# A change to a kernel

A Trainium2 kernel in raw Bass. Each change is traced through the code before it is run; then its result is given, and at the end why.

## The inputs

From the reference program:

~~~python
kernel_name = 'mk_vit_tower_cls_d1_tok_img256_r4_ca5121'
~~~

The reference program's inputs, by name, type and shape:

~~~text
x: float32 [128, 64, 64, 3]
cls_tok: float32 [1, 1, 64]
L0_tok_fc0_w: float32 [3, 32]
L0_tok_fc0_b: float32 [32]
L0_tok_sw0: float32 [32, 32, 20, 20]
L0_tok_cw0: float32 [32, 32]
L0_tok_cb0: float32 [32]
L0_tok_sw1: float32 [32, 32, 20, 20]
L0_tok_cw1: float32 [32, 32]
L0_tok_cb1: float32 [32]
L0_tok_sw2: float32 [32, 32, 20, 20]
L0_tok_cw2: float32 [32, 32]
L0_tok_cb2: float32 [32]
L0_tok_sw3: float32 [32, 32, 20, 20]
L0_tok_cw3: float32 [32, 32]
L0_tok_cb3: float32 [32]
L0_tok_fc1_w: float32 [32, 64]
L0_tok_fc1_b: float32 [64]
L0_tok_fc2_w: float32 [64, 1]
L0_tok_fc2_b: float32 [1]
L0_attn_in_w: float32 [64, 64]
L0_attn_in_b: float32 [64]
L0_attn_ln_g: float32 [64]
L0_attn_ln_b: float32 [64]
L0_attn_inproj_w: float32 [256, 64]
L0_attn_conv_w: float32 [128, 4]
L0_attn_conv_b: float32 [128]
L0_attn_xproj_w: float32 [48, 128]
L0_attn_dtproj_w: float32 [128, 16]
L0_attn_dtproj_b: float32 [128]
L0_attn_A_log: float32 [128, 16]
L0_attn_Dp: float32 [128]
L0_attn_outproj_w: float32 [64, 128]
L0_attn_out_w: float32 [64, 64]
L0_attn_out_b: float32 [64]
L0_attn_oln_g: float32 [64]
L0_attn_oln_b: float32 [64]
L0_ffn_gate_w: float32 [64, 16]
L0_ffn_gate_b: float32 [16]
L0_ffn_w1: float32 [16, 64, 128]
L0_ffn_b1: float32 [16, 128]
L0_ffn_w2: float32 [16, 128, 64]
L0_ffn_b2: float32 [16, 64]
L0_ffn_gamma: float32 [64]
L0_ffn_beta: float32 [64]
~~~

## The kernel

This version passes the check below. Parts that the changes do not touch are left out, as marked.

~~~python
import numpy as np
from contextlib import ExitStack
import concourse.bass as bass
from concourse import mybir
F32 = mybir.dt.float32
ACT = mybir.ActivationFunctionType
ALU = mybir.AluOpType
P = 128
B, H, W, CH, CIN = 128, 64, 64, 32, 3
M = 20
KR = 2 * M
CHUNK = 16
GI = 4
NG = CHUNK // GI
NCHUNK = B // CHUNK
LAYERS = 4
NB = 8
BC = 512
J = 4
KG = M // J
GX = NB * BC
DFT_N = 96
MIX_N = 96
MIX_K = 5
SK = M * 2 * CHUNK
FC1 = 64
def dft_constants():
    k, n = np.arange(M), np.arange(H)
    ang = 2 * np.pi * np.outer(n, k) / H
    cos, sin = np.cos(ang), np.sin(ang)
    fwd_w = np.zeros((P, DFT_N))
    fwd_re, fwd_im = np.zeros((P, DFT_N)), np.zeros((P, DFT_N))
    inv_h = np.zeros((P, P))
    inv_w = np.zeros((P, P))
    a = np.where(k == 0, 1.0, 2.0)
    for b in range(2):
        n0, k0 = 64 * b, KR * b
        fwd_w[n0:n0 + 64, k0:k0 + M] = cos / 8
        fwd_w[n0:n0 + 64, k0 + M:k0 + KR] = -sin / 8
        fwd_re[n0:n0 + 64, k0:k0 + KR:2] = cos / 8
        fwd_re[n0:n0 + 64, k0 + 1:k0 + KR:2] = -sin / 8
        fwd_im[n0:n0 + 64, k0:k0 + KR:2] = sin / 8
        fwd_im[n0:n0 + 64, k0 + 1:k0 + KR:2] = cos / 8
        inv_h[k0:k0 + KR:2, n0:n0 + 64] = cos.T / 8
        inv_h[k0 + 1:k0 + KR:2, n0:n0 + 64] = -sin.T / 8
        inv_w[k0:k0 + M, n0:n0 + 64] = (a * cos / 8).T
        inv_w[k0 + M:k0 + KR, n0:n0 + 64] = (-a * sin / 8).T
    return np.concatenate([fwd_w, fwd_re, fwd_im, inv_h, inv_w, np.eye(P)], 1).astype(np.float32)
def fno_program(nc, t, nchunk=NCHUNK):
    ctx = ExitStack()
    with ctx:
        def sb(name, shape):
            return ctx.enter_context(nc.sbuf_tensor(name, shape, F32))
        def sem(name):
            return ctx.enter_context(nc.semaphore(name))
        consts = sb("dft_consts", [P, 3 * DFT_N + 3 * P])
        fwd_w = consts[:, 0:DFT_N]
        fwd_h = [consts[:, DFT_N:2 * DFT_N], consts[:, 2 * DFT_N:3 * DFT_N]]
        inv_h = consts[:, 3 * DFT_N:3 * DFT_N + P]
        inv_w = consts[:, 3 * DFT_N + P:3 * DFT_N + 2 * P]
        ident = consts[:, 3 * DFT_N + 2 * P:3 * DFT_N + 3 * P]
        fc0_rhs = sb("fc0_rhs", [P, CH * 16])
        pw_rhs = sb("pw_rhs", [P, LAYERS, CH * J])
        dc_bias = sb("dc_bias", [CH, LAYERS, 2 * CHUNK])
# ... lines 65 to 68 left out
        fc2_bias = sb("fc2_bias", [P, 1])
        coords = sb("coords", [P, 2, NB * P])
        mix_w = sb("mix_w", [P, KG * M, P])
        S = sb("S", [P, 2, KG, CHUNK, M, 2])
        D = sb("D", [P, CH, 2 * KR])
        V = sb("V", [P, P, CH])
        x_T = sb("x_T", [P, CH, P])
        x_X = sb("x_X", [P, NG, GX])
        Y = sb("Y", [P, 2 * KR, CH])
        y_flat = Y[:, :, :].rearrange("p k c -> p (k c)")
        rows_out = y_flat[:, 0:NG * BC].rearrange("p (g n) -> p g n", g=NG)
        N_G1 = 8
        g1 = x_T[:, :, :].rearrange("p c n -> p (c n)").rearrange("p (a n) -> p a n", a=N_G1)
        ev = [ctx.enter_context(nc.psum_tensor(f"ev{i}", [P, BC], F32)) for i in range(4)]
        ga = [ctx.enter_context(nc.psum_tensor(f"ga{i}", [P, BC], F32)) for i in range(3)]
        fc2_ps = ctx.enter_context(nc.psum_tensor("fc2_ps", [P, BC], F32))
        N_EV, N_GA = len(ev), len(ga)
        cleared = sem("cleared")
        const_in = sem("const_in")
        bias_ready = sem("bias_ready")
        coords_in = [sem(f"coords_in{i}") for i in range(2)]
        mixw_in = sem("mixw_in")
        ev_ready = sem("ev_ready")
        ev_taken = sem("ev_taken")
        ga_ready = sem("ga_ready")
        ga_taken = sem("ga_taken")
        g1_used = sem("g1_used")
        rows_ready = sem("rows_ready")
        stored = sem("stored")
        TURN_D, INV_T, TURN_X, FWD_W, FWD_H, MIX_T = 5, 8, 8, 8, 2, KG * M // MIX_K
        TURN_V = TURN_S = TURN_X // 2
        EV_FIRST = NG * (TURN_V + FWD_W + FWD_H)
        EV_MID = MIX_T + NG * (TURN_D + INV_T + TURN_V + FWD_W + FWD_H)
        EV_LAST = MIX_T + NG * (TURN_D + INV_T + TURN_V)
        EV_CHUNK = EV_FIRST + (LAYERS - 1) * EV_MID + EV_LAST
        GA_MID = NG * (NB + TURN_S)
        G1_T = 16
        GA_LAST = NG * (NB + TURN_S + G1_T)
        GA_CHUNK = LAYERS * GA_MID + GA_LAST
        def phases(eng, run):
            def chunk_phases(chunk):
                ev_c, ga_c = chunk * EV_CHUNK, chunk * GA_CHUNK
                run("first", chunk, ev_c, ga_c, None)
                with eng.Fori(0, LAYERS - 1) as layer:
                    run("mid", chunk, ev_c + layer * EV_MID + EV_FIRST, ga_c + layer * GA_MID + GA_MID, layer)
                run("last", chunk, ev_c + (EV_FIRST + (LAYERS - 1) * EV_MID), ga_c + LAYERS * GA_MID, LAYERS - 1)
            with eng.Fori(0, nchunk) as chunk:
                chunk_phases(chunk)
        zeroed = [fc0_rhs[:, :], pw_rhs[:, :, :].rearrange("p a b -> p (a b)"),
                  fc2_lhs[:, :, :].rearrange("p a b -> p (a b)"),
                  mix_w[:, :, :].rearrange("p a b -> p (a b)"), D[:, :, :].rearrange("p a b -> p (a b)"),
                  V[:, :, :].rearrange("p a b -> p (a b)"),
# ... lines 121 to 123 left out
        def _(pool):
            for tile in zeroed:
                pool.memset(tile, 0.0).then_inc(cleared, 1)
            pool.memset(coords[:, :, :].rearrange("p a b -> p (a b)"), 1.0).then_inc(cleared, 1)
        once = [(consts[:, :], t["dft"])]
        for h in range(16):
# ... lines 130 to 132 left out
        for l in range(LAYERS):
            for q in range(J):
                once.append((pw_rhs[CH * q:CH * q + CH, l, CH * q:CH * q + CH], t["cw"][l]))
# ... lines 136 to 144 left out
        def _(sp):
            sp.wait_ge(cleared, len(zeroed) + 1)
            sp.nop().then_inc(stored, 16)
            def load_coords(chunk, g):
                sp.dma_start(coords[0:48, g % 2, :], t["coords"][bass.ds(chunk * NG + g, 1), :, :]
                             .rearrange("a p n -> (a p) n")).then_inc(coords_in[g % 2], 16)
            def load_mix(l):
                for j in range(J):
                    sp.dma_start(mix_w[CH * j:CH * j + CH, :, CH * j:CH * j + CH], t["sw"][l * J + j])\
                        .then_inc(mixw_in, 16)
            for g in range(2):
                load_coords(0, g)
            with nc.allow_non_contiguous_dma(reason="small weights, once"):
                for dst, src in once:
                    sp.dma_start(dst, src).then_inc(const_in, 16)
            load_mix(0)
            def chunk_loads(chunk, more):
                for g in range(2, NG):
                    sp.wait_ge(ga_taken, chunk * GA_CHUNK + (g - 2) * (NB + TURN_S) + NB + 1)
                    load_coords(chunk, g)
                if more:
                    for g in range(2):
                        sp.wait_ge(ga_taken, chunk * GA_CHUNK + (g + 2) * (NB + TURN_S) + NB + 1)
                        load_coords(chunk + 1, g)
                for l in range(1, LAYERS):
                    sp.wait_ge(ev_taken, chunk * EV_CHUNK + EV_FIRST + (l - 1) * EV_MID + MIX_T + 1)
                    load_mix(l)
                if more:
                    sp.wait_ge(ev_taken, chunk * EV_CHUNK + EV_FIRST + (LAYERS - 1) * EV_MID + MIX_T + 1)
                    load_mix(0)
                for g in range(NG):
                    sp.wait_ge(rows_ready, chunk * NG + g + 2)
                    rows = t["maps"][bass.ds(chunk * NG + g, 1), :, :].rearrange("a p n -> (a p n)")
                    rows = rows.rearrange("(b i q j w) -> j i q b w", b=2, i=NB, q=4, j=J)
                    for q in range(J):
                        sp.dma_start(rows[q], rows_out[CH * q:CH * q + NB, g, :]
                                     .rearrange("i (q b w) -> i q b w", q=4, b=2)).then_inc(stored, 16)
            if nchunk > 1:
                with sp.Fori(0, nchunk - 1) as chunk:
                    chunk_loads(chunk, True)
            chunk_loads(nchunk - 1, False)
            sp.wait_ge(stored, 16 * J * nchunk * NG + 16)
        @block.tensor
        def _(pe):
            pe.nop().then_inc(g1_used, 1)
            pe.nop().then_inc(g1_used, 1)
            pe.wait_ge(const_in, 16 * len(once))
            pe.wait_ge(bias_ready, 1)
            def run(kind, chunk, ev0, ga0, layer):
                n = {"ev": 0, "ga": 0}
                def ev_tile():
                    i = n["ev"]
                    pe.wait_ge(ev_taken, ev0 + max(i - N_EV + 1, 0) + 1)
                    n["ev"] += 1
                    return ev[i % N_EV]
                def ga_tile():
                    i = n["ga"]
                    pe.wait_ge(ga_taken, ga0 + max(i - N_GA + 1, 0) + 1)
                    n["ga"] += 1
                    return ga[i % N_GA]
                def mix():
                    if kind == "last":
                        pe.wait_ge(mixw_in, (chunk * LAYERS + LAYERS) * (16 * J))
                    else:
                        pe.wait_ge(mixw_in, (chunk * LAYERS + layer + 1) * (16 * J))
                    for i in range(MIX_T):
                        ps = ev_tile()
                        kg, k0 = i // (M // MIX_K), i % (M // MIX_K) * MIX_K
                        for k in range(MIX_K):
                            k1 = min(k0 + k, M - MIX_N // (2 * CHUNK))
                            out = ps[:, MIX_N * k:MIX_N * k + MIX_N]
                            dc = i == 0 and k == 0
                            last = pe.matmul(out, mix_w[:, kg * M + k0 + k, :],
                                             S[:, 0, kg, :, k1:k1 + MIX_N // (2 * CHUNK), :]
                                             .rearrange("p b k r -> p k b r"),
                                             start=True, stop=not dc)
                            if dc:
                                last = pe.matmul(out[:, 0:2 * CHUNK], ident[0:CH, :], dc_bias[:, bass.ds(layer, 1), :]
                                                 .rearrange("p a b -> p (a b)"), start=False, stop=True)
                        last.then_inc(ev_ready, 1)
                def turn_d(g):
                    for i in range(TURN_D):
                        ps = ev_tile()
                        for s in range(4):
                            u = 4 * i + s
                            b_hi, r, kg = u // (2 * KG), (u // KG) % 2, u % KG
                            b0 = g * GI + 2 * b_hi
                            rows = S[:, r, kg, b0:b0 + 2, :, :].rearrange("p b k r -> p (b k r)")
                            last = pe.transpose(ps[0:2 * KR, P * s:P * s + P], rows, ident)
                        last.then_inc(ev_ready, 1)
                def inverse_h(d_at):
                    pe.wait_ge(ev_taken, ev0 + d_at + 1)
                    for i in range(INV_T):
                        ps = ev_tile()
                        for s in range(4):
                            last = pe.matmul(ps[0:2 * KR, P * s:P * s + P], D[:, 4 * i + s, :], inv_h,
                                             start=True, stop=True)
                        last.then_inc(ev_ready, 1)
                    return n["ev"]
                def project_coords(g):
                    pe.wait_ge(coords_in[g % 2], (chunk * (NG // 2) + g // 2 + 1) * 16)
                    for i in range(NB):
                        ps = ga_tile()
                        pe.matmul(ps[:, :], coords[:, g % 2, P * i:P * i + P], fc0_rhs[:, :],
                                  start=True, stop=True).then_inc(ga_ready, 1)
                def inverse_w_and_pointwise(g, v_at):
                    pe.wait_ge(ev_taken, ev0 + v_at + 1)
                    for i in range(NB):
                        ps = ga_tile()
                        v = V[:, 16 * i:16 * i + 16, :].rearrange("p n c -> p (n c)")
                        pe.matmul(ps[:, :], inv_w, v, start=True, stop=False)
                        for q in range(4):
                            col = (4 * i + q) * P
                            last = pe.matmul(ps[:, P * q:P * q + P], x_X[:, g, col:col + P],
                                             pw_rhs[:, bass.ds(layer, 1), :].rearrange("p a n -> p (a n)"),
                                             start=False, stop=q == 3)
                        last.then_inc(ga_ready, 1)
                def turn_x(g):
                    written = n["ga"] - NB
                    for i in range(TURN_X):
                        pe.wait_ge(ga_taken, ga0 + written + i + 2)
                        ps = ga_tile() if i % 2 else ev_tile()
                        for q in range(4):
                            col = (4 * i + q) * P
                            last = pe.transpose(ps[:, P * q:P * q + P], x_X[:, g, col:col + P], ident)
                        last.then_inc(ga_ready if i % 2 else ev_ready, 1)
                    return n["ev"]
                def forward_w():
                    for i in range(FWD_W):
                        ps = ev_tile()
                        for s in range(4):
                            c = 4 * i + s
                            last = pe.matmul(ps[:, DFT_N * s:DFT_N * s + DFT_N],
                                             x_T[:, c, :], fwd_w, start=True, stop=True)
                        last.then_inc(ev_ready, 1)
                    return n["ev"]
                def forward_h(y_at):
                    pe.wait_ge(ev_taken, ev0 + y_at + 1)
                    for b_hi in range(FWD_H):
                        ps = ev_tile()
                        for kg in range(KG):
                            for r in range(2):
                                k0 = KR * b_hi + M * r + J * kg
                                last = pe.matmul(ps[:, DFT_N * kg:DFT_N * kg + DFT_N],
                                                 Y[:, k0:k0 + J, :].rearrange("p j c -> p (j c)"), fwd_h[r],
                                                 start=r == 0, stop=r == 1)
                        last.then_inc(ev_ready, 1)
                def head(g, x_at):
                    ga_base = n["ga"]
                    def fc2(i):
                        pe.wait_ge(ga_taken, ga0 + ga_base + J * i + J + 1)
                        if i == 0:
                            pe.wait_ge(rows_ready, chunk * NG + g + 1)
                        for q in range(J):
                            last = pe.matmul(fc2_ps[CH * q:CH * q + CH, :], fc2_lhs[:, i, :],
                                             g1[:, (J * i + q) % N_G1, :], start=i == 0, stop=i == NB // 2 - 1)
                        last.then_inc(g1_used, 1)
                    for i in range(NB // 2):
                        pe.wait_ge(ev_taken, ev0 + x_at - TURN_V + i + 2)
                        pe.wait_ge(ga_taken, ga0 + ga_base - TURN_S + i + 2)
                        for q in range(J):
                            ps = ga_tile()
                            r = CH * q
                            for half in range(2):
                                col = BC * (2 * i + half)
                                last = pe.matmul(ps[FC1 * half:FC1 * half + FC1, :], fc1_w[r:r + CH, :],
                                                 x_X[r:r + CH, g, col:col + BC], start=True, stop=True)
                            last.then_inc(ga_ready, 1)
                        if i >= 1:
                            fc2(i - 1)
                    fc2(NB // 2 - 1)
# ... lines 316 to 341 left out
        def _(dve):
# ... lines 343 to 349 left out
            def run(kind, chunk, ev0, ga0, layer):
                n = {"ev": 0}
                def ev_tile():
                    i = n["ev"]
                    dve.wait_ge(ev_ready, ev0 + i + 1)
                    n["ev"] += 1
                    return ev[i % N_EV]
                def take(dst, src):
                    dve.tensor_copy(dst, src).then_inc(ev_taken, 1)
                def mix():
                    for i in range(MIX_T):
                        ps = ev_tile()
                        kg, k0 = i // (M // MIX_K), i % (M // MIX_K) * MIX_K
                        z = ps[:, 0:MIX_K * MIX_N].rearrange("p (k n b r) -> p k n b r", k=MIX_K, r=2, b=CHUNK)
                        s = S[:, :, kg, :, k0:k0 + MIX_K, :].rearrange("p s b k r -> p s k b r")
                        own = [min(k0 + k, M - MIX_N // (2 * CHUNK)) for k in range(MIX_K)]
                        own = [k0 + k - own[k] for k in range(MIX_K)]
                        runs = [(0, MIX_K, 0)] if own[-1] == 0 else \
                            [(0, MIX_K - 2, 0), (MIX_K - 2, MIX_K - 1, 1), (MIX_K - 1, MIX_K, 2)]
                        for a, e, n_own in runs:
                            zz, ss = z[:, a:e, n_own], s[:, :, a:e]
                            dve.tensor_scalar(ss[:, 1, :, :, 1], zz[:, :, :, 0], -1.0, None, ALU.mult)
                            dve.tensor_copy(ss[:, 1, :, :, 0], zz[:, :, :, 1])
                            ins = dve.tensor_copy(ss[:, 0], zz)
                        ins.then_inc(ev_taken, 1)
                def turn_d():
                    for i in range(TURN_D):
                        take(D[0:2 * KR, :, 16 * i:16 * i + 16],
                             ev_tile()[0:2 * KR, :].rearrange("p (k c) -> p c k", c=CH))
                def inverse_h():
                    for i in range(INV_T):
                        take(V[0:2 * KR, :, 4 * i:4 * i + 4], ev_tile()[0:2 * KR, :].rearrange("p (c n) -> p n c", n=P))
                def turn_x(g):
                    for i in range(0, TURN_X, 2):
                        take(x_X[:, g, BC * i:BC * i + BC], ev_tile()[:, :])
                def forward_w():
                    for i in range(FWD_W):
                        ps = ev_tile()
                        take(Y[:, :, 4 * i:4 * i + 4],
                             ps[:, 0:4 * DFT_N].rearrange("p (c k) -> p k c", k=DFT_N)[:, 0:2 * KR, :])
                def forward_h(g):
                    for b_hi in range(FWD_H):
                        ps = ev_tile()
                        b0 = g * GI + 2 * b_hi
                        take(S[:, 0, :, b0:b0 + 2, :, :].rearrange("p g b k r -> p g (b k r)"),
                             ps[:, 0:KG * DFT_N].rearrange("p (g n) -> p g n", n=DFT_N)[:, :, 0:2 * KR])
                def maps(g):
                    dve.wait_ge(g1_used, chunk * (NG * J) + J * (g + 1) + 2)
                    dve.tensor_scalar(rows_out[:, g, :], fc2_ps[:, :], fc2_bias[:, :], None, ALU.add)\
                        .then_inc(rows_ready, 1)
                if kind != "first":
# ... lines 401 to 420 left out
        def _(act):
            act.wait_ge(const_in, 16 * len(once))
            act.nop().then_inc(ga_taken, 1)
            def run(kind, chunk, ev0, ga0, layer):
                n = 0
                for g in range(NG):
                    for i in range(NB):
                        act.wait_ge(ga_ready, ga0 + n + 1)
                        f = ACT.Copy if kind == "first" else ACT.Gelu
                        x_new = act.activation(x_X[:, g, BC * i:BC * i + BC], ga[n % N_GA][:, :], f)
                        if kind != "last":
                            x_new = act.activation(x_T[:, :, 16 * i:16 * i + 16],
                                                   ga[n % N_GA][:, :].rearrange("p (n c) -> p c n", c=CH), f)
                        x_new.then_inc(ga_taken, 1)
                        n += 1
                    for i in range(1, TURN_X, 2):
                        act.wait_ge(ga_ready, ga0 + n + 1)
                        act.activation(x_X[:, g, BC * i:BC * i + BC], ga[n % N_GA][:, :], ACT.Copy)\
                            .then_inc(ga_taken, 1)
                        n += 1
                    if kind == "last":
                        for m in range(G1_T):
                            act.wait_ge(ga_ready, ga0 + n + 1)
                            act.wait_ge(g1_used, chunk * (NG * J) + J * g + m // J + 1)
                            act.activation(g1[:, m % N_G1, :], ga[n % N_GA][:, :], ACT.Gelu, bias=fc1_bias[:, :])\
                                .then_inc(ga_taken, 1)
                            n += 1
            phases(act, run)
DM, DI, DS, DTR, DC, WS = 64, 128, 16, 16, 4, 32
SEQ = H + 1
BLK = 2048
NBLK = B * H // BLK
TAIL = B
NTOK = B * SEQ
SUB = 1024
NE, FF = 16, 128
EPS = 1e-5
BF16 = mybir.dt.bfloat16
U32 = mybir.dt.uint32
def token_program(nc, t):
    ctx = ExitStack()
    with ctx:
        def sb(name, shape, dt=F32):
            return ctx.enter_context(nc.sbuf_tensor(name, shape, dt))
        padded = []
        def wide(name, cols):
            tile = sb(name, [P, cols])
            padded.append(tile[:, :])
            return tile, tile[0:DM, :]
        table = {}
        def sem(name, per_block=0):
            table[name] = (ctx.enter_context(nc.semaphore(name)), per_block)
            return name
# ... lines 474 to 482 left out
        def column(name, n, src):
            return load(name, [n, 1], src.rearrange("(p a) -> p a", a=1))
        ident = load("t_ident", [P, P], t["dft"][:, 3 * DFT_N + 2 * P:3 * DFT_N + 3 * P])
# ... lines 486 to 498 left out
        A = load("A", [DI, DS], t["A_log"])
# ... lines 500 to 514 left out
        h0_all, h0 = wide("h0", BLK)
# ... lines 516 to 541 left out
        psA = ctx.enter_context(nc.psum_tensor("psA", [P, BLK], F32))
        psB = ctx.enter_context(nc.psum_tensor("psB", [P, BLK], F32))
        N_ZERO = 5 + len(padded)
        NSUB = BLK // SUB
        NS_ALL = NSUB * DS
        NTL = BLK // BC
        weights_in, zeroed = sem("weights_in"), sem("zeroed")
# ... lines 549 to 590 left out
        CHAIN = 34
# ... lines 592 to 598 left out
        def stand_alone(eng):
            eng.nop().then_inc(S_(wait_passed), 1)
# ... lines 601 to 615 left out
        def S_(name):
            return table[name][0]
        def cut(w):
            return [(c, min(BC, w - c)) for c in range(0, w, BC)]
# ... lines 620 to 626 left out
        def _(pool):
            pool.nop().then_inc(S_(raw_free), 1)
            pool.memset(eps[:, :], EPS).then_inc(S_(zeroed), 1)
            for d in decay:
                pool.memset(d[:, :], 0.0).then_inc(S_(zeroed), 1)
            pool.memset(parts[:, :], 0.0).then_inc(S_(zeroed), 1)
            for tile in padded:
                pool.memset(tile, 0.0).then_inc(S_(zeroed), 1)
            pool.memset(sel[:, :, :].rearrange("p a b -> p (a b)"), 0.0).then_inc(S_(zeroed), 1)
        @block.sync
        def _(sp):
            sp.wait_ge(S_(zeroed), N_ZERO)
            with nc.allow_non_contiguous_dma(reason="small weights, once"):
                for dst, src in loads:
                    sp.dma_start(dst[tuple(slice(None) for _ in dst.shape)], src).then_inc(S_(weights_in), 16)
                sp.dma_start(gate_b[:, :], t["gate_b"].rearrange("(a e) -> a e", a=1).to_broadcast([P, NE]))\
                    .then_inc(S_(weights_in), 16)
            sp.nop().then_inc(S_(stored), 16)
            gpb = B // GI // NBLK
            def body(blk, w, win):
                if w == BLK:
                    sp.wait_ge(S_(raw_free), blk + 1)
                    src = t["maps"][bass.ds(blk * gpb, gpb), :, :].rearrange("g p n -> (g p n)")
                    sp.dma_start(raw[:, :, :], src.rearrange("(j n w) -> n j w", n=P, w=W)).then_inc(S_(maps_in), 16)
                sp.wait_ge(S_(out_ready), blk + 2)
                sp.dma_start(t["out"][:, bass.ds(blk * BLK, w)], nrm[:, 0:w]).then_inc(S_(stored), 16)
            blocks(sp, body)
            sp.wait_ge(S_(stored), 16 * (NBLK + 2))
# ... lines 655 to 957 left out
def lay_out(x):
# ... lines 959 to 961 left out
    sw = np.stack([f[f"L0_tok_sw{i}"] for i in range(LAYERS)])
    sw = sw.reshape(LAYERS, CH, CH, M, KG, J).transpose(0, 5, 1, 4, 3, 2).reshape(LAYERS * J, CH, KG * M, CH)
    out = {
# ... lines 965 to 971 left out
        "iota": np.tile(np.arange(NE, dtype=np.float32), (P, 1)),
# ... lines 973 to 984 left out
def declare(nc, arrays):
    return {k: nc.dram_tensor(f"in_{k}", v.shape, mybir.dt.from_np(v.dtype), kind="ExternalInput").ap()
            for k, v in arrays.items()}
def kernel(**inputs):
# ... lines 989 to 993 left out
    t["maps"] = nc.dram_tensor("maps", (B // GI, P, P), F32).ap()
    t["out"] = nc.dram_tensor("out", (DM, NTOK), F32, kind="ExternalOutput").ap()
# ... lines 996 to 1004 left out
~~~

## The check

Each version is built for the chip and then run in the instruction-level simulator with its race detector on. The run must end, and the outputs must be finite and agree with the reference within bounds. A version can fail by a data race, a semaphore race, a deadlock, NaN or inf, wrong values, a read of memory that it has not written, or a refusal by the build. The simulator fills memory that was never written with NaN and refuses most reads of bytes that still belong to an earlier tile.

## Change 1, to the kernel above

~~~diff
--- before.py
+++ after.py
@@ -20,10 +20,11 @@
 KG = M // J
 GX = NB * BC
 DFT_N = 96
-MIX_N = 96
-MIX_K = 5
-SK = M * 2 * CHUNK
+MIX_N = 2 * CHUNK
+MIX_K = M // 2
+FWD_C = [(0, 12), (12, 24), (24, CH)]
 FC1 = 64
+HALF = 64
 def dft_constants():
     k, n = np.arange(M), np.arange(H)
     ang = 2 * np.pi * np.outer(n, k) / H
@@ -56,20 +57,21 @@
         consts = sb("dft_consts", [P, 3 * DFT_N + 3 * P])
         fwd_w = consts[:, 0:DFT_N]
         fwd_h = [consts[:, DFT_N:2 * DFT_N], consts[:, 2 * DFT_N:3 * DFT_N]]
-        inv_h = consts[:, 3 * DFT_N:3 * DFT_N + P]
-        inv_w = consts[:, 3 * DFT_N + P:3 * DFT_N + 2 * P]
+        inv_h = sb("inv_h", [P, H])
+        inv_w = sb("inv_w", [P, W])
         ident = consts[:, 3 * DFT_N + 2 * P:3 * DFT_N + 3 * P]
         fc0_rhs = sb("fc0_rhs", [P, CH * 16])
-        pw_rhs = sb("pw_rhs", [P, LAYERS, CH * J])
+        pw_all = sb("pw_all", [P, LAYERS, HALF])
+        pw_rhs = sb("pw_rhs", [P, HALF])
         dc_bias = sb("dc_bias", [CH, LAYERS, 2 * CHUNK])
         cb_raw = sb("cb_raw", [CH, LAYERS])
         fc1_w = sb("fc1_w", [P, FC1])
         fc1_bias = sb("fc1_bias", [P, 1])
         fc2_lhs = sb("fc2_lhs", [P, NB // 2, CH])
         fc2_bias = sb("fc2_bias", [P, 1])
-        coords = sb("coords", [P, 2, NB * P])
-        mix_w = sb("mix_w", [P, KG * M, P])
-        S = sb("S", [P, 2, KG, CHUNK, M, 2])
+        coords = sb("coords", [P, NB * P])
+        mix_w = sb("mix_w", [P, KG * M, HALF])
+        S = sb("S", [P, 2, KG, CHUNK, HALF])
         D = sb("D", [P, CH, 2 * KR])
         V = sb("V", [P, P, CH])
         x_T = sb("x_T", [P, CH, P])
@@ -80,26 +82,26 @@
         N_G1 = 8
         g1 = x_T[:, :, :].rearrange("p c n -> p (c n)").rearrange("p (a n) -> p a n", a=N_G1)
         ev = [ctx.enter_context(nc.psum_tensor(f"ev{i}", [P, BC], F32)) for i in range(4)]
-        ga = [ctx.enter_context(nc.psum_tensor(f"ga{i}", [P, BC], F32)) for i in range(3)]
-        fc2_ps = ctx.enter_context(nc.psum_tensor("fc2_ps", [P, BC], F32))
+        ga = [ctx.enter_context(nc.psum_tensor(f"ga{i}", [P, BC], F32)) for i in range(4)]
         N_EV, N_GA = len(ev), len(ga)
         cleared = sem("cleared")
         const_in = sem("const_in")
         bias_ready = sem("bias_ready")
-        coords_in = [sem(f"coords_in{i}") for i in range(2)]
+        coords_in = sem("coords_in")
         mixw_in = sem("mixw_in")
         ev_ready = sem("ev_ready")
         ev_taken = sem("ev_taken")
         ga_ready = sem("ga_ready")
         ga_taken = sem("ga_taken")
         g1_used = sem("g1_used")
+        wait_passed = sem("fno_wait_passed")
         rows_ready = sem("rows_ready")
         stored = sem("stored")
-        TURN_D, INV_T, TURN_X, FWD_W, FWD_H, MIX_T = 5, 8, 8, 8, 2, KG * M // MIX_K
+        TURN_D, INV_T, TURN_X, FWD_W, FWD_H, MIX_T = 5, 8, 8, 2 * len(FWD_C), 2, KG * M // MIX_K
         TURN_V = TURN_S = TURN_X // 2
         EV_FIRST = NG * (TURN_V + FWD_W + FWD_H)
         EV_MID = MIX_T + NG * (TURN_D + INV_T + TURN_V + FWD_W + FWD_H)
-        EV_LAST = MIX_T + NG * (TURN_D + INV_T + TURN_V)
+        EV_LAST = MIX_T + NG * (TURN_D + INV_T + TURN_V + 1)
         EV_CHUNK = EV_FIRST + (LAYERS - 1) * EV_MID + EV_LAST
         GA_MID = NG * (NB + TURN_S)
         G1_T = 16
@@ -114,25 +116,29 @@
                 run("last", chunk, ev_c + (EV_FIRST + (LAYERS - 1) * EV_MID), ga_c + LAYERS * GA_MID, LAYERS - 1)
             with eng.Fori(0, nchunk) as chunk:
                 chunk_phases(chunk)
-        zeroed = [fc0_rhs[:, :], pw_rhs[:, :, :].rearrange("p a b -> p (a b)"),
+        zeroed = [fc0_rhs[:, :], pw_all[:, :, :].rearrange("p a b -> p (a b)"),
                   fc2_lhs[:, :, :].rearrange("p a b -> p (a b)"),
                   mix_w[:, :, :].rearrange("p a b -> p (a b)"), D[:, :, :].rearrange("p a b -> p (a b)"),
-                  V[:, :, :].rearrange("p a b -> p (a b)"),
+                  S[:, :, :, :, :].rearrange("p a g b k -> p (a g b k)"), V[:, :, :].rearrange("p a b -> p (a b)"),
                   dc_bias[:, :, :].rearrange("p a b -> p (a b)")]
         block = ctx.enter_context(nc.Block())
         @block.gpsimd
         def _(pool):
             for tile in zeroed:
                 pool.memset(tile, 0.0).then_inc(cleared, 1)
-            pool.memset(coords[:, :, :].rearrange("p a b -> p (a b)"), 1.0).then_inc(cleared, 1)
+            pool.memset(coords[:, :], 1.0).then_inc(cleared, 1)
         once = [(consts[:, :], t["dft"])]
+        for b in range(2):
+            once.append((inv_h[H * b:H * b + KR, :], t["dft"][0:KR, 3 * DFT_N:3 * DFT_N + H]))
+            once.append((inv_w[W * b:W * b + KR, :], t["dft"][0:KR, 3 * DFT_N + P:3 * DFT_N + P + W]))
         for h in range(16):
             once.append((fc0_rhs[3 * h:3 * h + 3, CH * h:CH * h + CH], t["fc0_w"]))
         once.append((fc0_rhs[48:49, :].rearrange("p (h c) -> p h c", c=CH),
                      t["fc0_b"].rearrange("(a x c) -> a x c", a=1, x=1).to_broadcast([1, 16, CH])))
         for l in range(LAYERS):
             for q in range(J):
-                once.append((pw_rhs[CH * q:CH * q + CH, l, CH * q:CH * q + CH], t["cw"][l]))
+                n2 = q % 2
+                once.append((pw_all[CH * q:CH * q + CH, l, CH * n2:CH * n2 + CH], t["cw"][l]))
             once.append((cb_raw[:, l:l + 1], t["cb"][l].rearrange("(c a) -> c a", a=1)))
         for q in range(J):
             once.append((fc1_w[CH * q:CH * q + CH, :], t["fc1_w"]))
@@ -146,26 +152,25 @@
             sp.wait_ge(cleared, len(zeroed) + 1)
             sp.nop().then_inc(stored, 16)
             def load_coords(chunk, g):
-                sp.dma_start(coords[0:48, g % 2, :], t["coords"][bass.ds(chunk * NG + g, 1), :, :]
-                             .rearrange("a p n -> (a p) n")).then_inc(coords_in[g % 2], 16)
+                sp.dma_start(coords[0:48, :], t["coords"][bass.ds(chunk * NG + g, 1), :, :]
+                             .rearrange("a p n -> (a p) n")).then_inc(coords_in, 16)
             def load_mix(l):
                 for j in range(J):
-                    sp.dma_start(mix_w[CH * j:CH * j + CH, :, CH * j:CH * j + CH], t["sw"][l * J + j])\
+                    j2 = j % 2
+                    sp.dma_start(mix_w[CH * j:CH * j + CH, :, CH * j2:CH * j2 + CH], t["sw"][l * J + j])\
                         .then_inc(mixw_in, 16)
-            for g in range(2):
-                load_coords(0, g)
+            load_coords(0, 0)
             with nc.allow_non_contiguous_dma(reason="small weights, once"):
                 for dst, src in once:
                     sp.dma_start(dst, src).then_inc(const_in, 16)
             load_mix(0)
             def chunk_loads(chunk, more):
-                for g in range(2, NG):
-                    sp.wait_ge(ga_taken, chunk * GA_CHUNK + (g - 2) * (NB + TURN_S) + NB + 1)
+                for g in range(1, NG):
+                    sp.wait_ge(ga_taken, chunk * GA_CHUNK + (g - 1) * (NB + TURN_S) + NB + 1)
                     load_coords(chunk, g)
                 if more:
-                    for g in range(2):
-                        sp.wait_ge(ga_taken, chunk * GA_CHUNK + (g + 2) * (NB + TURN_S) + NB + 1)
-                        load_coords(chunk + 1, g)
+                    sp.wait_ge(ga_taken, chunk * GA_CHUNK + (NG - 1) * (NB + TURN_S) + NB + 1)
+                    load_coords(chunk + 1, 0)
                 for l in range(1, LAYERS):
                     sp.wait_ge(ev_taken, chunk * EV_CHUNK + EV_FIRST + (l - 1) * EV_MID + MIX_T + 1)
                     load_mix(l)
@@ -175,9 +180,9 @@
                 for g in range(NG):
                     sp.wait_ge(rows_ready, chunk * NG + g + 2)
                     rows = t["maps"][bass.ds(chunk * NG + g, 1), :, :].rearrange("a p n -> (a p n)")
-                    rows = rows.rearrange("(b i q j w) -> j i q b w", b=2, i=NB, q=4, j=J)
+                    rows = rows.rearrange("(b a i q n w) -> a n i q b w", b=2, a=2, i=NB, q=4, n=2)
                     for q in range(J):
-                        sp.dma_start(rows[q], rows_out[CH * q:CH * q + NB, g, :]
+                        sp.dma_start(rows[q // 2, q % 2], rows_out[CH * q:CH * q + NB, g, :]
                                      .rearrange("i (q b w) -> i q b w", q=4, b=2)).then_inc(stored, 16)
             if nchunk > 1:
                 with sp.Fori(0, nchunk - 1) as chunk:
@@ -186,7 +191,6 @@
             sp.wait_ge(stored, 16 * J * nchunk * NG + 16)
         @block.tensor
         def _(pe):
-            pe.nop().then_inc(g1_used, 1)
             pe.nop().then_inc(g1_used, 1)
             pe.wait_ge(const_in, 16 * len(once))
             pe.wait_ge(bias_ready, 1)
@@ -202,6 +206,20 @@
                     pe.wait_ge(ga_taken, ga0 + max(i - N_GA + 1, 0) + 1)
                     n["ga"] += 1
                     return ga[i % N_GA]
+                def ev_pair():
+                    i = n["ev"]
+                    pe.wait_ge(ev_taken, ev0 + max(i - N_EV + 2, 0) + 1)
+                    n["ev"] += 2
+                    passed()
+                    return [ev[i % N_EV], ev[(i + 1) % N_EV]]
+                def ga_pair():
+                    i = n["ga"]
+                    pe.wait_ge(ga_taken, ga0 + max(i - N_GA + 2, 0) + 1)
+                    n["ga"] += 2
+                    passed()
+                    return [ga[i % N_GA], ga[(i + 1) % N_GA]]
+                def passed():
+                    pe.nop().then_inc(wait_passed, 1)
                 def mix():
                     if kind == "last":
                         pe.wait_ge(mixw_in, (chunk * LAYERS + LAYERS) * (16 * J))
@@ -209,60 +227,74 @@
                         pe.wait_ge(mixw_in, (chunk * LAYERS + layer + 1) * (16 * J))
                     for i in range(MIX_T):
                         ps = ev_tile()
+                        passed()
                         kg, k0 = i // (M // MIX_K), i % (M // MIX_K) * MIX_K
                         for k in range(MIX_K):
-                            k1 = min(k0 + k, M - MIX_N // (2 * CHUNK))
-                            out = ps[:, MIX_N * k:MIX_N * k + MIX_N]
-                            dc = i == 0 and k == 0
-                            last = pe.matmul(out, mix_w[:, kg * M + k0 + k, :],
-                                             S[:, 0, kg, :, k1:k1 + MIX_N // (2 * CHUNK), :]
-                                             .rearrange("p b k r -> p k b r"),
-                                             start=True, stop=not dc)
-                            if dc:
-                                last = pe.matmul(out[:, 0:2 * CHUNK], ident[0:CH, :], dc_bias[:, bass.ds(layer, 1), :]
-                                                 .rearrange("p a b -> p (a b)"), start=False, stop=True)
+                            for jj in range(2):
+                                h = slice(HALF * jj, HALF * jj + HALF)
+                                last = pe.matmul(ps[h, MIX_N * k:MIX_N * k + MIX_N], mix_w[h, kg * M + k0 + k, :],
+                                                 S[h, 0, kg, :, 2 * (k0 + k):2 * (k0 + k) + 2], start=True, stop=True)
+                            if i == 0 and k == 0:
+                                last = pe.matmul(ps[:, 0:MIX_N], ident[0:CH, :], dc_bias[:, bass.ds(layer, 1), :]
+                                                 .rearrange("p a b -> p (a b)"), start=False, stop=True,
+                                                 skip_group_check=True)
                         last.then_inc(ev_ready, 1)
                 def turn_d(g):
                     for i in range(TURN_D):
                         ps = ev_tile()
                         for s in range(4):
                             u = 4 * i + s
-                            b_hi, r, kg = u // (2 * KG), (u // KG) % 2, u % KG
-                            b0 = g * GI + 2 * b_hi
-                            rows = S[:, r, kg, b0:b0 + 2, :, :].rearrange("p b k r -> p (b k r)")
-                            last = pe.transpose(ps[0:2 * KR, P * s:P * s + P], rows, ident)
+                            bc, r, kg = u // (2 * KG), (u // KG) % 2, u % KG
+                            b0 = g * GI + 2 * bc
+                            rows = S[:, r, kg, b0:b0 + 2, :].rearrange("p b k -> p (b k)")
+                            last = pe.transpose(ps[:, P * s:P * s + P], rows, ident)
                         last.then_inc(ev_ready, 1)
                 def inverse_h(d_at):
                     pe.wait_ge(ev_taken, ev0 + d_at + 1)
-                    for i in range(INV_T):
-                        ps = ev_tile()
-                        for s in range(4):
-                            last = pe.matmul(ps[0:2 * KR, P * s:P * s + P], D[:, 4 * i + s, :], inv_h,
-                                             start=True, stop=True)
-                        last.then_inc(ev_ready, 1)
+                    for i in range(0, INV_T, 2):
+                        pair = ev_pair()
+                        for s in range(8):
+                            for bp, ps in enumerate(pair):
+                                r = HALF * bp
+                                for bc in range(2):
+                                    last = pe.matmul(ps[HALF * bc:HALF * bc + KR, H * s:H * s + H],
+                                                     D[r:r + KR, 4 * i + s, KR * bc:KR * bc + KR], inv_h[r:r + KR, :],
+                                                     start=True, stop=True)
+                                if s == 7:
+                                    last.then_inc(ev_ready, 1)
                     return n["ev"]
                 def project_coords(g):
-                    pe.wait_ge(coords_in[g % 2], (chunk * (NG // 2) + g // 2 + 1) * 16)
+                    pe.wait_ge(coords_in, (chunk * NG + g + 1) * 16)
                     for i in range(NB):
                         ps = ga_tile()
-                        pe.matmul(ps[:, :], coords[:, g % 2, P * i:P * i + P], fc0_rhs[:, :],
+                        at = NB // 2 * (i % 2) + i // 2
+                        pe.matmul(ps[:, :], coords[:, P * at:P * at + P], fc0_rhs[:, :],
                                   start=True, stop=True).then_inc(ga_ready, 1)
                 def inverse_w_and_pointwise(g, v_at):
                     pe.wait_ge(ev_taken, ev0 + v_at + 1)
-                    for i in range(NB):
-                        ps = ga_tile()
-                        v = V[:, 16 * i:16 * i + 16, :].rearrange("p n c -> p (n c)")
-                        pe.matmul(ps[:, :], inv_w, v, start=True, stop=False)
-                        for q in range(4):
-                            col = (4 * i + q) * P
-                            last = pe.matmul(ps[:, P * q:P * q + P], x_X[:, g, col:col + P],
-                                             pw_rhs[:, bass.ds(layer, 1), :].rearrange("p a n -> p (a n)"),
-                                             start=False, stop=q == 3)
-                        last.then_inc(ga_ready, 1)
+                    for i in range(NB // 2):
+                        pair = ga_pair()
+                        for bp in range(2):
+                            for bc, ps in enumerate(pair):
+                                r, n0 = HALF * bc, H * bp + 16 * i
+                                pe.matmul(ps[HALF * bp:HALF * bp + HALF, :], inv_w[r:r + KR, :],
+                                          V[r:r + KR, n0:n0 + 16, :].rearrange("p n c -> p (n c)"),
+                                          start=True, stop=True)
+                        for s in range(8):
+                            for bc, ps in enumerate(pair):
+                                r = HALF * bc
+                                for bp in range(2):
+                                    col = (8 * i + s) * P + HALF * bp
+                                    last = pe.matmul(ps[HALF * bp:HALF * bp + HALF, HALF * s:HALF * s + HALF],
+                                                     x_X[r:r + HALF, g, col:col + HALF], pw_rhs[r:r + HALF, :],
+                                                     start=False, stop=True, skip_group_check=True)
+                                if s == 7:
+                                    last.then_inc(ga_ready, 1)
                 def turn_x(g):
                     written = n["ga"] - NB
                     for i in range(TURN_X):
-                        pe.wait_ge(ga_taken, ga0 + written + i + 2)
+                        pe.wait_ge(ga_taken, ga0 + written + 2 * (i // 2) + 3)
+                        passed()
                         ps = ga_tile() if i % 2 else ev_tile()
                         for q in range(4):
                             col = (4 * i + q) * P
@@ -270,40 +302,53 @@
                         last.then_inc(ga_ready if i % 2 else ev_ready, 1)
                     return n["ev"]
                 def forward_w():
-                    for i in range(FWD_W):
-                        ps = ev_tile()
-                        for s in range(4):
-                            c = 4 * i + s
-                            last = pe.matmul(ps[:, DFT_N * s:DFT_N * s + DFT_N],
-                                             x_T[:, c, :], fwd_w, start=True, stop=True)
-                        last.then_inc(ev_ready, 1)
+                    for c0, c1 in FWD_C:
+                        pair = ev_pair()
+                        for c in range(c0, c1):
+                            for bp, ps in enumerate(pair):
+                                r = HALF * bp
+                                for bc in range(2):
+                                    last = pe.matmul(ps[HALF * bc:HALF * bc + HALF, KR * (c - c0):KR * (c - c0) + KR],
+                                                     x_T[r:r + HALF, c, HALF * bc:HALF * bc + HALF],
+                                                     fwd_w[r:r + HALF, KR * bp:KR * bp + KR], start=True, stop=True)
+                                if c == c1 - 1:
+                                    last.then_inc(ev_ready, 1)
                     return n["ev"]
                 def forward_h(y_at):
                     pe.wait_ge(ev_taken, ev0 + y_at + 1)
-                    for b_hi in range(FWD_H):
-                        ps = ev_tile()
+                    pair = ev_pair()
+                    for bp in range(2):
                         for kg in range(KG):
                             for r in range(2):
-                                k0 = KR * b_hi + M * r + J * kg
-                                last = pe.matmul(ps[:, DFT_N * kg:DFT_N * kg + DFT_N],
-                                                 Y[:, k0:k0 + J, :].rearrange("p j c -> p (j c)"), fwd_h[r],
-                                                 start=r == 0, stop=r == 1)
-                        last.then_inc(ev_ready, 1)
+                                for bc, ps in enumerate(pair):
+                                    p0 = HALF * bc
+                                    col = KR * (KG * bp + kg)
+                                    for jj in range(2):
+                                        k0 = KR * bp + M * r + J * kg + 2 * jj
+                                        last = pe.matmul(ps[HALF * jj:HALF * jj + HALF, col:col + KR],
+                                                         Y[p0:p0 + HALF, k0:k0 + 2, :].rearrange("p j c -> p (j c)"),
+                                                         fwd_h[r][p0:p0 + HALF, KR * bc:KR * bc + KR],
+                                                         start=r == 0, stop=r == 1)
+                                    if bp == 1 and kg == KG - 1 and r == 1:
+                                        last.then_inc(ev_ready, 1)
                 def head(g, x_at):
                     ga_base = n["ga"]
+                    fc2_ps = ev_tile()
+                    passed()
                     def fc2(i):
                         pe.wait_ge(ga_taken, ga0 + ga_base + J * i + J + 1)
-                        if i == 0:
-                            pe.wait_ge(rows_ready, chunk * NG + g + 1)
+                        passed()
                         for q in range(J):
                             last = pe.matmul(fc2_ps[CH * q:CH * q + CH, :], fc2_lhs[:, i, :],
                                              g1[:, (J * i + q) % N_G1, :], start=i == 0, stop=i == NB // 2 - 1)
-                        last.then_inc(g1_used, 1)
+                        last.then_inc(g1_used if i < NB // 2 - 1 else ev_ready, 1)
                     for i in range(NB // 2):
                         pe.wait_ge(ev_taken, ev0 + x_at - TURN_V + i + 2)
                         pe.wait_ge(ga_taken, ga0 + ga_base - TURN_S + i + 2)
+                        passed()
                         for q in range(J):
                             ps = ga_tile()
+                            passed()
                             r = CH * q
                             for half in range(2):
                                 col = BC * (2 * i + half)
@@ -359,44 +404,39 @@
                 def mix():
                     for i in range(MIX_T):
                         ps = ev_tile()
+                        if i == 0:
+                            dve.tensor_copy(pw_rhs[:, :], pw_all[:, bass.ds(layer, 1), :].rearrange("p a n -> p (a n)"))
                         kg, k0 = i // (M // MIX_K), i % (M // MIX_K) * MIX_K
-                        z = ps[:, 0:MIX_K * MIX_N].rearrange("p (k n b r) -> p k n b r", k=MIX_K, r=2, b=CHUNK)
-                        s = S[:, :, kg, :, k0:k0 + MIX_K, :].rearrange("p s b k r -> p s k b r")
-                        own = [min(k0 + k, M - MIX_N // (2 * CHUNK)) for k in range(MIX_K)]
-                        own = [k0 + k - own[k] for k in range(MIX_K)]
-                        runs = [(0, MIX_K, 0)] if own[-1] == 0 else \
-                            [(0, MIX_K - 2, 0), (MIX_K - 2, MIX_K - 1, 1), (MIX_K - 1, MIX_K, 2)]
-                        for a, e, n_own in runs:
-                            zz, ss = z[:, a:e, n_own], s[:, :, a:e]
-                            dve.tensor_scalar(ss[:, 1, :, :, 1], zz[:, :, :, 0], -1.0, None, ALU.mult)
-                            dve.tensor_copy(ss[:, 1, :, :, 0], zz[:, :, :, 1])
-                            ins = dve.tensor_copy(ss[:, 0], zz)
-                        ins.then_inc(ev_taken, 1)
+                        z = ps[:, 0:MIX_K * MIX_N].rearrange("p (k b r) -> p b k r", k=MIX_K, r=2)
+                        s = S[:, :, kg, :, 2 * k0:2 * (k0 + MIX_K)].rearrange("p s b (k r) -> p s b k r", r=2)
+                        dve.tensor_scalar(s[:, 1, :, :, 1], z[:, :, :, 0], -1.0, None, ALU.mult)
+                        dve.tensor_copy(s[:, 1, :, :, 0], z[:, :, :, 1])
+                        take(s[:, 0], z)
                 def turn_d():
                     for i in range(TURN_D):
-                        take(D[0:2 * KR, :, 16 * i:16 * i + 16],
-                             ev_tile()[0:2 * KR, :].rearrange("p (k c) -> p c k", c=CH))
+                        take(D[:, :, 16 * i:16 * i + 16], ev_tile()[:, :].rearrange("p (k c) -> p c k", c=CH))
                 def inverse_h():
                     for i in range(INV_T):
-                        take(V[0:2 * KR, :, 4 * i:4 * i + 4], ev_tile()[0:2 * KR, :].rearrange("p (c n) -> p n c", n=P))
+                        bp, c0 = i % 2, 8 * (i // 2)
+                        take(V[0:HALF + KR, H * bp:H * bp + H, c0:c0 + 8],
+                             ev_tile()[0:HALF + KR, :].rearrange("p (c n) -> p n c", n=H))
                 def turn_x(g):
                     for i in range(0, TURN_X, 2):
                         take(x_X[:, g, BC * i:BC * i + BC], ev_tile()[:, :])
                 def forward_w():
-                    for i in range(FWD_W):
-                        ps = ev_tile()
-                        take(Y[:, :, 4 * i:4 * i + 4],
-                             ps[:, 0:4 * DFT_N].rearrange("p (c k) -> p k c", k=DFT_N)[:, 0:2 * KR, :])
+                    for c0, c1 in FWD_C:
+                        for bp in range(2):
+                            take(Y[:, KR * bp:KR * bp + KR, c0:c1],
+                                 ev_tile()[:, 0:KR * (c1 - c0)].rearrange("p (c k) -> p k c", k=KR))
                 def forward_h(g):
-                    for b_hi in range(FWD_H):
-                        ps = ev_tile()
-                        b0 = g * GI + 2 * b_hi
-                        take(S[:, 0, :, b0:b0 + 2, :, :].rearrange("p g b k r -> p g (b k r)"),
-                             ps[:, 0:KG * DFT_N].rearrange("p (g n) -> p g n", n=DFT_N)[:, :, 0:2 * KR])
+                    for bc in range(2):
+                        b0 = g * GI + 2 * bc
+                        take(S[:, 0, :, b0:b0 + 2, 0:KR].rearrange("p g b k -> p b g k"),
+                             ev_tile()[:, 0:2 * KG * KR].rearrange("p (b g k) -> p b g k", b=2, g=KG))
                 def maps(g):
-                    dve.wait_ge(g1_used, chunk * (NG * J) + J * (g + 1) + 2)
-                    dve.tensor_scalar(rows_out[:, g, :], fc2_ps[:, :], fc2_bias[:, :], None, ALU.add)\
+                    dve.tensor_scalar(rows_out[:, g, :], ev_tile()[:, :], fc2_bias[:, :], None, ALU.add)\
                         .then_inc(rows_ready, 1)
+                    dve.nop().then_inc(ev_taken, 1)
                 if kind != "first":
                     mix()
                     turn_d()
@@ -425,11 +465,14 @@
                 n = 0
                 for g in range(NG):
                     for i in range(NB):
-                        act.wait_ge(ga_ready, ga0 + n + 1)
+                        act.wait_ge(ga_ready, ga0 + 2 * (n // 2) + 2)
                         f = ACT.Copy if kind == "first" else ACT.Gelu
-                        x_new = act.activation(x_X[:, g, BC * i:BC * i + BC], ga[n % N_GA][:, :], f)
+                        bc, h0 = i % 2, 16 * (i // 2)
+                        blocks = x_X[:, g, 2 * BC * (i // 2):2 * BC * (i // 2) + 2 * BC]
+                        x_new = act.activation(blocks.rearrange("p (s a n) -> p s a n", s=8, a=2)[:, :, bc, :],
+                                               ga[n % N_GA][:, :].rearrange("p (s n) -> p s n", s=8), f)
                         if kind != "last":
-                            x_new = act.activation(x_T[:, :, 16 * i:16 * i + 16],
+                            x_new = act.activation(x_T[:, :, H * bc + h0:H * bc + h0 + 16],
                                                    ga[n % N_GA][:, :].rearrange("p (n c) -> p c n", c=CH), f)
                         x_new.then_inc(ga_taken, 1)
                         n += 1
@@ -441,7 +484,10 @@
                     if kind == "last":
                         for m in range(G1_T):
                             act.wait_ge(ga_ready, ga0 + n + 1)
-                            act.wait_ge(g1_used, chunk * (NG * J) + J * g + m // J + 1)
+                            if m // J == 1:
+                                act.wait_ge(rows_ready, chunk * NG + g + 1)
+                            else:
+                                act.wait_ge(g1_used, chunk * (NG * (J - 1)) + (J - 1) * g + max(m // J - 1, 0) + 1)
                             act.activation(g1[:, m % N_G1, :], ga[n % N_GA][:, :], ACT.Gelu, bias=fc1_bias[:, :])\
                                 .then_inc(ga_taken, 1)
                             n += 1
~~~

### Trace

**Step 1. The hunks in order.**
- Constants: `MIX_N` 32, `MIX_K` 10, `FWD_C`, `HALF`.
- Buffers: `inv_h` and `inv_w` become tiles. `pw_all` is added with a small `pw_rhs`, `coords` is single, `mix_w` is halved and `S` is padded to 64.
- PSUM and semaphores: `ga` has 4 banks and `fc2_ps` goes. `coords_in` is single and `fno_wait_passed` is new.
- Counts: `FWD_W` 6, and `EV_LAST` gains 1 per group.
- Pool and SP: `S` is zeroed, the loads are new, and the `maps` store has a new view.
- PE: pairs, 64-row tiles, a `dc` matmul on `ps[:, 0:MIX_N]`, and `fc2_ps` taken from `ev`.
- DVE: `pw_rhs` copy, new `mix`, `turn_d`, `inverse_h`, `forward_w` and `forward_h`, and `maps` with a `nop`.
- ACT: pair waits, new `x_X`/`x_T` views, new `g1` waits.

**Step 2. Space.** Bytes per partition: consts 2688, inverse tables 512, fc0 2048, pw 1280, dc 512, fc1/fc2 about 790, coords 4096, mix_w 25600, S 40960, D 10240, V 16384, x_T 16384, x_X 65536, Y 10240. The sum is about 197,270, below 208 KiB. PSUM holds 4 + 4 = 8 banks.

**Step 3. Event counts.** `MIX_T` = 100/10 = 10. `EV_FIRST` = 4·(4+6+2) = 48, `EV_MID` = 10+4·25 = 110, `EV_LAST` = 10+4·18 = 82. DVE takes 6 tiles in `forward_w`, 2 in `forward_h` and one in `maps`, which agrees. 110 is not a multiple of 4, but tiles 0 to 3 of a phase wait for `ev0 + 1`, meaning every earlier tile is taken. `ev_pair` at i needs tile i-3 taken, and `i - N_EV + 2` plus the initial 1 gives that. `ga` per phase is 48 or 112, always even at a pair.

**Step 4. Mix.** Does the bias survive the `start=True` calls? At k = 0, jj = 0 clears quadrants 0-1 and jj = 1 clears quadrants 2-3, then `dc` adds. The later k=1 starts clear bits and not data. Columns are (b r) on both operands, and 10·32 = 320 fit. DVE's `(k b r)` view agrees.
The `dc` matmul uses rows 0-31 and writes all quadrants of the bank, just after jj = 1 used rows 64-127 into quadrants 2-3. The Trainium skill's PSUM page says different row tiles may not write one bank at once. It reports the measured error within one tiling mode, and these two shapes differ, so this is only a doubt.

**Step 5. Forward path.** `x_T[r:r+64, c, 64bc..]` with `fwd_w[r.., 40bp..]` gives partition 64bc+h and columns 40(c-c0), at most 480. `Y` receives `KR*bp` and c0:c1. `forward_h` keeps row tile bc on bank bc. Its r = 0 starts for jj 0 and 1 lie in separate quadrants, and r = 1 follows before another start there. Column 40·(5bp+kg) ends at 400. DVE places bp as the image inside `b0:b0+2`. The order holds.

**Step 6. Inverse path.** `turn_d` reads 2·64 columns, including pads 40-63, and `S` is zeroed for them. Column 4u+j = 40bc+20r+4kg+j matches D's slices. `inverse_h`, last trip i = 6, has channels 24 to 31. Are PSUM partitions 40-63 read unwritten by `ev_tile()[0:HALF + KR, :]`? The four ev tiles of `turn_x` in phase "first" cover all four banks, 128 partitions and 512 columns, so the bytes are finite, and V rows 40-63 are not used later. `inverse_w` starts each bank × 64 partitions once, then the pointwise matmuls accumulate with the same row tile.

**Step 7. New names.** `pw_rhs` is written by DVE after mix tile 0 is ready, so PE has finished the older layer's reads. PE reads it only after later `ev_taken` values. `inv_h` rows 0-39 and 64-103 are loaded, exactly those read. `at = 4*(i%2)+i//2` gives bc and h block. `load_coords(g)` waits for eight taken tiles of g-1, so one buffer and one semaphore suffice.

**Step 8. ACT and x_X.** ACT waits for both tiles of a pair. PE can fill both, since four banks exist. `turn_x` waits for `written + 2*(i//2) + 3`, which is both halves plus the initial 1. Transposed partitions are 64bc+32hh+c, so q = 2a+n, and row 2(4i+q)+n matches `(b a i q n w)`.

**Step 9. g1.** Per group `g1_used` rises 3. m = 0..3 needs 3g+1, all earlier fc2(2) done. m = 4..7 needs `rows_ready` of g-1, hence fc2(3). m = 8 needs 3g+2 and m = 12 needs 3g+3. All slots are protected and no cycle appears in the printed part.

**Step 10. Release of the fc2 bank.** Formerly a bank of its own was guarded by `pe.wait_ge(rows_ready, chunk * NG + g + 1)`, attached to the reading instruction. That wait is removed. Now DVE does `dve.tensor_scalar(rows_out[:, g, :], ev_tile()[:, :], ...)` with `rows_ready`, then `dve.nop().then_inc(ev_taken, 1)`. Does the nop prove that the read ended?
The Trainium skill's PSUM page says a nop belongs to the sequencer, which waits only for earlier instructions to be dispatched. An increment on it is no completion signal.

**Step 11. Does another wait cover it?** Take the last group of a chunk: f = 81, bank `ev[1]`. The next chunk's tile 1 waits for `ev_taken >= ev0 + 1`, exactly the value the nop supplies. Its `turn_x` also waits for `ga_taken`, from ACT work fed by `project_coords`; neither depends on `maps`. PE no longer waits for `rows_ready`, and ACT's wait comes only in a later head. No later DVE engine instruction is needed to reach the count. The PE transpose into `ev[1]` and the DVE read of `ev[1]` are thus unordered if the nop does not follow completion. For group 0, tile f+4 has the same threshold if `turn_d(1)` follows the head; the call order is in left-out lines.

**Step 12. Other left-out orders.** The call order of phases on PE and DVE and DVE's `stored` wait are left out, so nothing is built on them.

**Step 13. Weighing.** Layout, counts, space and start flags close. The open fault is the nop release of the fc2 bank, with the `dc` row tile as a lesser doubt in the same class. In time the gap is wide, so values would likely be right, but a race detector that treats nop as sequencer work should report it. A detector that orders the nop behind DVE work would let the version pass. The forecast is a data race on an `ev` bank.

Verdict before the run: it fails with a data race (chance of passing: 45 in 100).

### Result

The version failed with a semaphore race.

~~~text
SemaphoreRace: DVE (I-7817) increments semaphore 106:ev_taken from 419 to 420 and is not ordered after PE (I-5470)'s wait for it >= 419, which can be met by DVE (I-7804) (incremented it to 417), DVE (I-7808) (incremented it to 418), DVE (I-7812) (incremented it to 419) and also by DVE (I-7804) (incremented it to 417), DVE (I-7808) (incremented it to 418) and this update: on hardware the wait may pass after either.
~~~

## Trying a fix

Step 10 found it: `dve.nop().then_inc(ev_taken, 1)` in `maps` is most likely I-7817, raising 419 to 420 unordered behind the copy I-7812. PE's wait, I-5470, could count either. The nop must first wait for `rows_ready`, which the `tensor_scalar` raises on completion.

~~~diff
--- before.py
+++ after.py
@@ -437,4 +437,5 @@
                     dve.tensor_scalar(rows_out[:, g, :], ev_tile()[:, :], fc2_bias[:, :], None, ALU.add)\
                         .then_inc(rows_ready, 1)
+                    dve.wait_ge(rows_ready, chunk * NG + g + 2)
                     dve.nop().then_inc(ev_taken, 1)
                 if kind != "first":
~~~

SP already waits for `chunk * NG + g + 2` before it stores group g, so the same count proves that this group's `tensor_scalar` finished. The nop then follows both the bank's read and every earlier copy. No semaphore count or space changes, and DVE waits only for its own earlier instruction, so no cycle arises. A fault hidden behind this one, such as the row tile of the `dc` matmul, remains the main risk. Chance of passing: 77 in 100.

The patched version passed the check.

The run confirms that the DVE `nop` was the fault, and no second one showed; the patched version was not run on a chip. The patch cures it: the `rows_ready` count is met only when the `tensor_scalar` completes, so `ev_taken` rises after it. DVE gives up dispatching past that point until then. That I-7817 is the nop and I-7812 a copy was inferred, since the DVE call order is in left-out lines.

## Why change 1 failed

The rule that decides the case is that, where every increment of the semaphore is by 1, as here, an increment which a wait did not count is safe only when it is ordered after that wait, or after the increments that the wait counted. By the Trainium skill's PSUM page, as in step 10, a nop's increment has neither order by itself.

Before the change, `maps` raised only `rows_ready`, on the `tensor_scalar` itself. Each `take` raised `ev_taken` on an engine instruction, in DVE's strict FIFO.

A chip could be harmed: PE could read `V` early, if the wait is the one at `v_at`, or write a bank still being read.

The trace in hindsight. Step 10 found the right line and the right rule. Step 11 stopped short. It asked only whether the nop proves its own `tensor_scalar` finished, and looked for a PE write into the fc2 bank.

It never asked whether the nop's increment could overtake those of the copies before it, attached in `take`: `dve.tensor_copy(dst, src).then_inc(ev_taken, 1)`. They share the counter, so a PE wait just below the nop's value can be met by the wrong set of increments, unless PE has passed that wait before it issues the fc2 matmuls that the nop's tile needs. Step 3 counted totals as if increments arrived in program order. The printed `take`, the nop, and exact waits such as `ev0 + v_at + 1` were enough to raise the question of a semaphore race. Whether a wait is exposed depends on the call order in the left-out lines: were each head run right after its own `turn_x`, PE would pass its waits on the earlier copies before fc2 finishes.

Step 13 leaned on timing and on a detector that might order the nop, although step 10 had already cited the rule against it.

The `dc` row-tile doubt of step 4 is in lines the patched version keeps. Its pass shows only that this check did not object and settles nothing about the chip.

To carry over. When a nop increments a semaphore that engine instructions on the same queue also increment, check whether it can overtake their increments and satisfy a wait meant for them, as well as whether it signals its own neighbour too early.
